# A change to a kernel

A Trainium2 kernel in raw Bass. Each change is traced through the code before it is run; then its result is given, and at the end why.

## The inputs

From the reference program:

~~~python
kernel_name = 'mk_conv_preact_d2_conv_nhwc128_r2_2c2d84'
~~~

The reference program's inputs, by name, type and shape:

~~~text
x: float32 [1, 256, 256, 64]
L0_conv_mask: float32 [1, 256, 256]
L0_conv_ln_in_w: float32 [64]
L0_conv_ln_in_b: float32 [64]
L0_conv_w_ap: float32 [64, 64]
L0_conv_b_ap: float32 [64]
L0_conv_w_ag: float32 [64, 64]
L0_conv_b_ag: float32 [64]
L0_conv_w_bp: float32 [64, 64]
L0_conv_b_bp: float32 [64]
L0_conv_w_bg: float32 [64, 64]
L0_conv_b_bg: float32 [64]
L0_conv_w_g: float32 [64, 64]
L0_conv_b_g: float32 [64]
L0_conv_w_z: float32 [64, 64]
L0_conv_b_z: float32 [64]
L0_conv_ln_out_w: float32 [64]
L0_conv_ln_out_b: float32 [64]
L1_conv_alpha_in: float32 [1]
L1_conv_beta_in: float32 [1]
L1_conv_W_la: float32 [64, 64]
L1_conv_b_la: float32 [64]
L1_conv_W_ga: float32 [64, 64]
L1_conv_b_ga: float32 [64]
L1_conv_W_lb: float32 [64, 64]
L1_conv_b_lb: float32 [64]
L1_conv_W_gb: float32 [64, 64]
L1_conv_b_gb: float32 [64]
L1_conv_alpha_o: float32 [1]
L1_conv_beta_o: float32 [1]
L1_conv_W_go: float32 [64, 64]
L1_conv_b_go: float32 [64]
L1_conv_W_lo: float32 [64, 64]
L1_conv_b_lo: float32 [64]
~~~

## The kernel

This version passes the check below. Parts that the changes do not touch are left out, as marked.

~~~python
import numpy as np
from contextlib import ExitStack
import concourse.bass as bass
from concourse import mybir
ROWS = 256
COLS = 256
CH = 64
P = 128
ROW = 2 * CH
GR = 4
NG = ROWS // GR
BANK = 512
CHUNK = 16
NQ = CH // CHUNK
LOAD_ROWS = 16
LOAD_SLOTS = 4
LG = LOAD_ROWS // GR
BR = 32
BG = BR // GR
NB = ROWS // BR
HR = 16
HG = HR // GR
HS = 4
AHEAD = 4
SPREAD_LAG = 5
TG = 16
NT = NG // TG
QW = 4 * 2 * CHUNK
W_G = NQ * QW
W_Z = W_G + ROW
W_N = W_Z + ROW
# ... lines 32 to 37 stand in the diff
V_LNW, V_LNB, V_OW, V_OB, V_AI, V_BI, V_AO, V_BO, V_N = range(9)
def build(nc, x, mask, w0, w1, bias0, bias1, vecs, consts, norm_consts, spread, ones3, out):
# ... lines 40 to 45 stand in the diff
    x_tok = x[0].rearrange("r (p q) c -> p r (q c)", q=2)
    out_tok = out[0].rearrange("r (p q) c -> p r (q c)", q=2)
    p_dram = nc.dram_tensor("p_scratch", [P, CH // 2, 2 * ROWS * 2], f32, kind="Internal").ap()
    p_blocks = p_dram.rearrange("p c (q r e) -> p (c q) (r e)", q=2, e=2)
    ctx = ExitStack()
    with ctx:
        def sb(name, cols, dt=f32):
            return ctx.enter_context(nc.sbuf_tensor(name, [P, cols], dt))
        def sem(name):
            return ctx.enter_context(nc.semaphore(name))
        XT_ALL = sb("XT_ALL", NG * BANK)
        XT = XT_ALL[:, :].rearrange("p (r n) -> p r n", n=P)
        halves = XT_ALL[:, :].bitcast(f16)
        AB = sb("AB", 2 * 2 * CHUNK * ROWS)
        CF = sb("CF", C_N)
        RAW = sb("RAW", W_N)
        EFF = sb("EFF", W_N)
        BROW = sb("BROW", ROW, bf16)
        ONES3 = sb("ONES3", P, bf16)
        MS = sb("MS", 2 * BANK)
        S1 = sb("S1", BANK)
        WK = sb("WK", 7 * BANK)
# ... lines 68 to 74 stand in the diff
            return halves[:, ds(g * (2 * BANK) + i * BANK, BANK)]
        ident = CF[:, C_ID:C_ID + P]
        group_mean = CF[:, C_GM:C_GM + P]
        ones = CF[:, C_ONES:C_ONES + P]
        bias_all = RAW[:, 0:W_Z]
        shift_all = EFF[:, W_Z:W_N]
        xs = AB[:, 0:LOAD_SLOTS * LOAD_ROWS * ROW].rearrange("p (s r m) -> p s r m", s=LOAD_SLOTS, m=ROW)
        at = LOAD_SLOTS * LOAD_ROWS * ROW
        def part(n):
            nonlocal at
            at += n
            return AB[:, at - n:at]
        zn = xs.rearrange("p s r m -> p (s r m)")[:, 0:8 * BANK].rearrange("p (s n) -> p s n", s=8)
        NCF = part(L_N)
        maskn = part(2 * COLS)
        brow0 = part(W_N)
        spread_sb = part(TG * P // 2).bitcast(bf16)
        sq = part(2 * BANK).rearrange("p (s n) -> p s n", s=2)
        ve, sd, rt, tmp = (part(BANK) for _ in range(4))
        parts3 = part(BANK // 2).bitcast(bf16)
        cs = part(P)
        wW = part(W_N)
# ... lines 97 to 102 stand in the diff
        xb = AB[:, 2 * CH * BR * 2:4 * CH * BR * 2].rearrange("p (s r m) -> p s r m", s=HS, m=ROW)
        sig = WK[:, 0:4 * 256].rearrange("p (s t k) -> p s t k", s=4, k=2 * CHUNK)
        st = WK[:, 1024:1024 + 4 * BANK].rearrange("p (s n e) -> p s n e", s=2, e=2)
        sqp = WK[:, 6 * BANK:7 * BANK]
        biased = [WK[:, 0:BANK], WK[:, BANK:2 * BANK], WK[:, 6 * BANK:7 * BANK], S1[:, :]]
        pn = WK[:, 0:2 * BANK].rearrange("p (s r m) -> p s r m", s=2, m=ROW)
        pt = WK[:, 2 * BANK:4 * BANK].rearrange("p (s n) -> p s n", s=2)
        sg = [WK[:, 4 * BANK:5 * BANK], WK[:, 5 * BANK:6 * BANK], MS[:, 0:BANK], MS[:, BANK:2 * BANK]]
        maskT = MS[:, 0:BANK].rearrange("p (q r) -> p q r", q=2)
        S2 = MS[:, BANK:2 * BANK]
        brow1 = MS[:, 0:W_N]
# ... lines 114 to 123 left out
        bn_done = sem("bn_done")
# ... lines 125 to 129 left out
        small_in = sem("small_in")
        small_out = sem("small_out")
        var_ready = sem("var_ready")
        std_ready = sem("std_ready")
        norm_ready = sem("norm_ready")
        folded = sem("folded")
# ... lines 136 to 141 stand in the diff
        zc_done = sem("zc_done")
        sq_ready = sem("sq_ready")
        mm2_done = sem("mm2_done")
        rb_zero = sem("rb_zero")
# ... lines 146 to 151 left out
        bias_added = sem("bias_added")
        prod_done_v = sem("prod_done_v")
        gate_bias_added = sem("gate_bias_added")
# ... lines 155 to 169 left out
        y_done = sem("y_done")
        xadd_done = sem("xadd_done")
        x1tr_done = sem("x1tr_done")
        x1back_done = sem("x1back_done")
# ... lines 174 to 181 stand in the diff
            if last is not None:
                last(n - 1)
        LOWS_V = [u for u in range(TG) if u % 3 == 1]
        def low_count(u):
            return NG - TG + sum(v not in LOWS_V for v in range(u + 1))
        def reached(eng, semaphore, value):
            if not isinstance(value, int) or value > 0:
                eng.wait_ge(semaphore, value)
        @block.sync
        def _(sp):
            def load_x(row, s):
                for h in range(2):
                    sp.dma_start(xs[:, s, h * LOAD_ROWS // 2:(h + 1) * LOAD_ROWS // 2, :],
                                 x_tok[:, ds(row + h * LOAD_ROWS // 2, LOAD_ROWS // 2), :]).then_inc(xs_in[s], 16)
# ... lines 196 to 207 left out
            for dst, src in ((NCF, norm_consts), (VEC[:, :], vecs), (RAW[:, :], w0),
                             (brow0[0:2, :], bias0), (spread_sb, spread), (ONES3[:, :], ones3)):
                sp.dma_start(dst, src).then_inc(consts_in, 16)
            for layer in range(2):
                if layer == 0:
                    sp.wait_ge(small_out, 4)
                    sp.dma_start(RAW[:, :], w1).then_inc(raw1_in, 16)
                def store_pair(q, pair):
# ... lines 216 to 218 left out
                    sp.wait_ge(st_ready, q * CHUNK + (2 * pair + 2 + CH * layer))
# ... lines 220 to 227 left out
                def load_rows(row, s):
                    for h in range(2):
                        sp.dma_start(xb[:, s, h * HR // 2:(h + 1) * HR // 2, :],
                                     x_tok[:, ds(row + h * HR // 2, HR // 2), :]).then_inc(xb_in[s], 16)
                def store_rows(row, s):
                    sp.dma_start(out_tok[:, ds(row, HR), :], xb[:, s]).then_inc(xb_stored[s], 16)
# ... lines 234 to 236 left out
                for pair in range(CHUNK // 2):
                    store_pair(NQ - 1, pair)
                    if layer == 0 and pair == 1:
                        sp.wait_ge(ein_done, CH * layer + CH - CHUNK + 2 * pair + 2)
                        load_rows(0, 0)
                    if pair == 3:
                        sp.wait_ge(ein_done, CH * layer + CH - CHUNK + 2 * pair + 2)
                        for s in range(2):
                            sp.wait_ge(p_stored[s], 16 * (CH // 4 * layer + (CH - CHUNK) // 4))
                    if 3 <= pair < 6:
                        load_p(0, 0, (pair - 3,))
                for s in range(2):
                    sp.wait_ge(p_stored[s], 16 * (CH // 4) * (layer + 1))
# ... lines 250 to 256 left out
                with sp.Fori(0, NB // 2 - 1) as b2:
                    for s in range(2):
                        for h in range(2):
# ... lines 260 to 264 left out
                            if layer == 0:
                                sp.wait_ge(x1tr_done, groups)
# ... lines 267 to 283 left out
        def _(pe):
            def mm(dst, lhsT, rhs, start=True, stop=True):
                return nc.tensor.matmul(dst, lhsT, rhs, start=start, stop=stop)
            pe.wait_ge(ident_in, 16)
            def transpose_loads(t4):
                for s in range(LOAD_SLOTS):
                    for u in range(LG):
# ... lines 291 to 294 left out
                        for r in range(GR):
                            last = nc.tensor.transpose(PS[:, g % 4, r * P:(r + 1) * P], xs[:, s, u * GR + r, :], ident)
                        last.then_inc(tr_done, 1)
            transpose_loads(0)
            pe.wait_ge(mask_in, 16)
            for q in range(2):
                for h in range(2):
                    src = maskn.rearrange("p (h c q) -> p h q c", h=2, q=2)[:, h, q]
                    last = nc.tensor.transpose(PS[:, 7, (2 * q + h) * P:(2 * q + h + 1) * P], src, ident)
            last.then_inc(mask_tr, 1)
# ... lines 305 to 307 left out
            def small(pairs):
                smalls[0] += 1
                pe.wait_ge(small_in, smalls[0])
                for args in pairs:
                    last = mm(*args)
                last.then_inc(small_out, 1)
            pe.wait_ge(mask_ready, 1)
            small([(PS[:, 7, 0:1], group_mean, T[:, 0:1])])
            small([(PS[:, 7, 2:3], group_mean, T[:, 3:4])])
# ... lines 317 to 319 left out
            small([(PS[:, 7, 4:5], cm, T[:, 8:9])])
            def fold_weights():
                small([(PS[:, 5, :], drop, wW[:, 0:BANK], True, False),
                       (PS[:, 5, :], lnb_col, RAW[:, 0:BANK], False, False),
                       (PS[:, 5, :], bsel, brow0[0:2, 0:BANK], False, True),
                       (PS[:, 6, 0:P], drop, wW[:, W_G:W_Z], True, False),
                       (PS[:, 6, 0:P], lnb_col, RAW[:, W_G:W_Z], False, False),
# ... lines 327 to 333 stand in the diff
                reached(pe, zn_done, t * TG + max(u - 1, 0))
                mm(PS[:, 5 + u % 2, :], spread_sb[:, u * P:(u + 1) * P], parts3).then_inc(bc_done, 1)
            def round_(t):
                spread = 0
                for u in range(TG + 1):
                    if u < TG:
                        reached(pe, sq_ready, t * TG + (u - 3))
                        mm(PS[:, u % 4, :], cs, XT[:, ds(t * (TG * GR) + u * GR, GR), :].rearrange("p r n -> p (r n)")
                           ).then_inc(mm1_done, 1)
                    if u >= 1:
                        v = u - 1
                        pe.wait_ge(sq_ready, t * TG + (v + 1))
                        if v == 0:
                            reached(pe, var_ready, t + 1)
                        s0 = L_SEL + 30 - 2 * v
                        mm(PS[0:96, 4, :], NCF[:, s0:s0 + 96], sq[:, v % 2], v == 0, v == TG - 1).then_inc(mm2_done, 1)
                    if isinstance(t, int) and t == 0:
# ... lines 351 to 357 stand in the diff
                            spread += 1
                assert spread in (0, TG)
# ... lines 360 to 369 stand in the diff
                    return mm(dst, lo, w_hi[:, ds(column, QW)], False, True)
                def project(q, g):
                    bank = PS[:, g % 4, :]
                    n = q * NG + (g - 3)
                    if layer == 0:
                        reached(pe, prod_done[0], n)
# ... lines 376 to 382 stand in the diff
                        project(q, g)
                    for g in range(AHEAD):
                        project(q + 1, g)
# ... lines 386 to 390 left out
                    for c in range(CHUNK):
                        reached(pe, free, q * CHUNK + (max(c - 3, 0) + CH * layer))
                        for jq in range(2):
                            for kq in range(2):
                                last = mm(PS[:, 4 + c % 4, jq * ROWS:(jq + 1) * ROWS],
                                          ab[:, kq, 2 * c + 1, jq::2], ab[:, kq, 2 * c, :], kq == 0, kq == 1)
                        last.then_inc(ein_done, 1)
                pe.wait_ge(folded, layer + 1)
# ... lines 399 to 407 left out
                else:
                    pe.wait_ge(brow1_in, 16)
                    small([(PS[:, 5, :], shift_all, RAW[:, 0:BANK], True, False),
# ... lines 411 to 413 left out
                           (PS[:, 6, P:2 * P], ones[0:2, :], brow1[0:2, W_Z:W_N])])
                    pe.wait_ge(biases_ready, 1)
                rounds(pe, chunk, NQ, 1 - layer)
                if layer == 1:
                    small([(PS[:, 7, 0:1], ones, T[:, 0:1])])
                    small([(PS[:, 7, 2:3], ones, T[:, 3:4])])
                w_out = (EFF if layer == 0 else RAW)[:, W_Z:W_N]
                base = NG * layer
                pe.wait_ge(free, CH * (layer + 1) if layer == 1 else CH)
                for step in range(NG + 3):
                    g = step
                    if g < NG:
                        pe.wait_ge(pn_done, base + g + 1)
                        reached(pe, pt_ready, base + g - 1)
                        for r in range(GR):
                            last = nc.tensor.transpose(PS[:, 4 + g % 2, r * P:(r + 1) * P], pn[:, g % 2, r, :], ident)
                        last.then_inc(tb_done, 1)
# ... lines 431 to 437 stand in the diff
                        pe.wait_ge(pt_ready, base + g + 1)
                        reached(pe, y_done, base + g - 1)
                        bank = PS[:, 6 + g % 2, :]
                        mm(bank, ONES3[:, :], BROW[:, :].unsqueeze(1).to_broadcast([P, GR, ROW]), True, False)
                        for r in range(GR):
                            last = mm(bank[:, r * P:(r + 1) * P], pt[:, g % 2, r * P:(r + 1) * P], w_out,
                                      False, r == GR - 1)
                        last.then_inc(z_done, 1)
                    g = step - 3
                    if layer == 0 and 0 <= g < NG:
# ... lines 448 to 454 stand in the diff
                                                       xb[:, row // HR % HS, row % HR, :], ident)
                        last.then_inc(x1tr_done, 1)
                    g = step - 1
                    if layer == 1 and 0 <= g < NG:
                        if g < 2:
                            pe.wait_ge(gate_bias_added, g + 3)
# ... lines 461 to 473 stand in the diff
                for g in range(LG * LOAD_SLOTS):
                    n = t4 * (LG * LOAD_SLOTS) + g
                    act.wait_ge(tr_done, n + 1)
                    nc.scalar.activation(XT[:, ds(n * GR, GR), :].rearrange("p r n -> p (r n)"), PS[:, g % 4, :],
                                         ACT.Copy).then_inc(xt_ready, 1)
            transposed(0)
            act.wait_ge(mask_tr, 1)
            nc.scalar.activation(maskT.rearrange("p q r -> p (q r)"), PS[:, 7, :], ACT.Copy).then_inc(mask_ready, 1)
            with act.Fori(1, ROWS // LOAD_ROWS // LOAD_SLOTS) as t4:
                transposed(t4)
            def root(n, dst, src):
                act.wait_ge(var_ready, n)
                nc.scalar.activation(dst, src, ACT.Sqrt).then_inc(std_ready, 1)
            root(1, T[:, 5:6], T[:, 4:5])
            act.wait_ge(norm_ready, 1)
            def centred(t):
                for u in range(TG):
                    n = t * TG + u
                    act.wait_ge(mm1_done, n + 1)
                    nc.scalar.activation(XT[:, ds(n * GR, GR), :].rearrange("p r n -> p (r n)"), PS[:, u % 4, :],
                                         ACT.Identity, bias=T[:, 15:16], scale=CF[:, C_NE0:C_NE0 + 1]
                                         ).then_inc(zc_done, 1)
# ... lines 496 to 501 stand in the diff
                centred(t)
            for u in range(TG):
                n = NG - TG + u
                act.wait_ge(zn_done, n + 1)
                nc.scalar.activation(half(n, 0), zn[:, u % 8], ACT.Copy).then_inc(hi_done, 1)
            for layer in range(2):
                base = NQ * NG * layer
                def gates(q, g4):
                    for u in range(4):
                        n = q * NG + (g4 * 4 + u)
                        if layer == 0:
                            act.wait_ge(proj_done[0], n + 1)
                            reached(act, prod_done[0], n - 3)
                            nc.scalar.activation(
                                sig[:, u], PS[:, u, :].rearrange("p (t k) -> p t k", k=4 * CHUNK)[:, :, 0:2 * CHUNK],
                                ACT.Sigmoid, scale=T[:, 22:23]).then_inc(sig_done, 1)
                        else:
                            act.wait_ge(bias_added, n + 1)
                            tile = biased[u].rearrange("p (t k) -> p t k", k=4 * CHUNK)[:, :, 0:2 * CHUNK]
                            nc.scalar.activation(tile, tile, ACT.Sigmoid).then_inc(sig_done, 1)
                def chunk(q, last=False):
# ... lines 523 to 526 left out
                    for c in range(CHUNK):
                        s = (c // 2) % 2
                        act.wait_ge(ein_done, q * CHUNK + (c + 1 + CH * layer))
# ... lines 530 to 532 left out
                        nc.scalar.activation(st[:, s, :, c % 2], PS[:, 4 + c % 4, :], ACT.Copy).then_inc(st_ready, 1)
# ... lines 534 to 544 left out
                for s in range(2):
                    act.wait_ge(p_stored[s], 16 * (CH // 4) * (layer + 1))
                def finish_steps(g0, n_steps, lo):
                    for k in range(n_steps):
                        g = g0 + k
                        if lo[0] <= k < lo[1]:
                            act.wait_ge(tb_done, g + (1 + base))
                            reached(act, z_done, g + (base - 1))
                            if layer == 1:
                                nc.scalar.activation(pt[:, k % 2], PS[:, 4 + k % 2, :], ACT.Identity,
                                                     bias=T[:, 8:9], scale=T[:, 6:7]).then_inc(pt_ready, 1)
                            else:
                                nc.scalar.activation(pt[:, k % 2], PS[:, 4 + k % 2, :], ACT.Copy
                                                     ).then_inc(pt_ready, 1)
                                ahead = isinstance(g, int) and g < AHEAD
                                if ahead:
                                    act.wait_ge(proj_done[0], NQ * NG + g + 1)
                                else:
                                    act.wait_ge(g_done, g - (AHEAD - 1))
                                reached(act, xadd_done, g - 3)
                                nc.scalar.activation(sg[k % 4], PS[:, k if ahead else k % 2, :], ACT.Sigmoid,
                                                     scale=T[:, 22:23]).then_inc(sg_done, 1)
                        if layer == 1 and lo[2] <= k < lo[3]:
                            act.wait_ge(gate_bias_added, g)
                            tile = sg[(k - 1) % 4]
                            nc.scalar.activation(tile, tile, ACT.Sigmoid).then_inc(sg_done, 1)
# ... lines 571 to 578 stand in the diff
                    finish_steps(i * 16, 16, (0, 16, 0, 16))
                finish_steps(NG, first, (0, 0, 0, first))
                if layer == 0:
                    root(NT + 3, T[:, 5:6], T[:, 4:5])
                    root(NT + 4, T[:, 17:18], T[:, 16:17])
        @block.gpsimd
        def _(pool):
            def low(n, u):
                pool.wait_ge(hi_done, n + 1)
                nc.gpsimd.tensor_tensor(half(n, 1), zn[:, u % 8], half(n, 0), ALU.subtract).then_inc(lo_done, 1)
# ... lines 589 to 602 left out
            with pool.Fori(0, NB // 2) as b2:
                for s in range(HS):
                    pool.wait_ge(xb_in[s], b2 * 32 + 32)
                    for u in range(HG):
# ... lines 607 to 609 left out
                        nc.gpsimd.tensor_tensor(rows, rows, sg[g % 4], ALU.add).then_inc(xadd_done, 1)
# ... lines 611 to 617 left out
            with pool.Fori(0, NQ) as q:
                pool.wait_ge(ein_done, q * CHUNK + CH)
# ... lines 620 to 623 left out
        def _(dve):
            steps = [0]
            counts = {"small": 0}
            def step(ins):
                steps[0] += 1
                ins.then_inc(dve_step, 1)
                dve.wait_ge(dve_step, steps[0])
            def answer():
                counts["small"] += 1
                dve.wait_ge(small_out, counts["small"])
            def col(i):
                return T[:, i:i + 1]
            V = nc.vector
            def final(ins, semaphore, value):
                ins.then_inc(semaphore, 1)
                dve.wait_ge(semaphore, value)
            def rsqrt(dst, var, std, n, tmp_):
                dve.wait_ge(std_ready, n)
                step(V.reciprocal(dst, std))
                step(V.scalar_tensor_tensor(tmp_, dst, -0.5, dst, ALU.mult, ALU.mult))
                step(V.tensor_tensor(tmp_, tmp_, var, ALU.mult))
                return V.scalar_tensor_tensor(dst, tmp_, 1.5, dst, ALU.add, ALU.mult)
            def group_norm(n):
                V.bn_aggr(T[:, 0:2], REC[:, :]).then_inc(small_in, 1)
                answer()
                step(V.tensor_copy(col(2), PS[:, 7, 0:1]))
                step(V.tensor_tensor(col(7), col(0), col(2), ALU.subtract))
                V.scalar_tensor_tensor(col(3), col(7), col(7), col(1), ALU.mult, ALU.add).then_inc(small_in, 1)
                answer()
# ... lines 653 to 658 stand in the diff
                step(V.tensor_tensor(spare, src, spare_bf, ALU.subtract))
                step(V.tensor_copy(dst[32:33, :], spare[32:33, :]))
                step(V.tensor_copy(spare_bf, spare))
                step(V.tensor_tensor(spare, spare, spare_bf, ALU.subtract))
                done(V.tensor_copy(dst[64:65, :], spare[64:65, :]))
# ... lines 664 to 667 left out
            def record(t4):
                for g in range(LG * LOAD_SLOTS):
                    n = t4 * (LG * LOAD_SLOTS) + g
                    dve.wait_ge(xt_ready, n + 1)
                    V.bn_stats(REC[:, ds(n * 6, 6)], XT[:, ds(n * GR, GR), :].rearrange("p r n -> p (r n)")
                               ).then_inc(bn_done, 1)
            with dve.Fori(0, ROWS // LOAD_ROWS // LOAD_SLOTS) as t4:
                record(t4)
            dve.wait_ge(bn_done, NG)
            group_norm(1)
            dve.wait_ge(consts_in, 16 * N_CONSTS)
            V.tensor_scalar(cs, NCF[:, L_CM:L_CM + P], col(6), None, ALU.mult).then_inc(small_in, 1)
            answer()
            step(V.tensor_copy(col(14), PS[:, 7, 4:5]))
            final(V.scalar_tensor_tensor(col(15), col(14), CF[:, C_NE0:C_NE0 + 1], CF[:, C_E0:C_E0 + 1],
                                         ALU.mult, ALU.add), norm_ready, 1)
            step(V.tensor_scalar(wW[:, 0:W_Z], RAW[:, 0:W_Z], VEC[:, V_LNW:V_LNW + 1], None, ALU.mult))
            step(V.tensor_scalar(wW[:, W_Z:W_N], RAW[:, W_Z:W_N], VEC[:, V_OW:V_OW + 1], None, ALU.mult))
            step(V.tensor_scalar(lnb_col, NCF[:, L_ECOL:L_ECOL + P], VEC[:, V_LNB:V_LNB + 1], None, ALU.mult))
            V.tensor_scalar(lnb_all, ones, VEC[:, V_OB:V_OB + 1], None, ALU.mult).then_inc(small_in, 1)
            answer()
            w_all = wW[:, 0:W_Z]
# ... lines 690 to 702 stand in the diff
            step(V.tensor_tensor(w_lo, w_all, w_hi, ALU.subtract))
            split3(BROW[:, :], PS[:, 6, 2 * P:3 * P], lambda ins: final(ins, folded, 1))
            def normalise(t, last=False):
                dve.wait_ge(mm2_done, t * TG + TG)
                V.tensor_scalar(ve[0:96, :], PS[0:96, 4, :], EPS, None, ALU.add).then_inc(var_ready, 1)
                dve.wait_ge(std_ready, t + 2)
                r, w = rt[0:96, :], tmp[0:96, :]
                chain(t, V.reciprocal(r, sd[0:96, :]))
                chain(t, V.scalar_tensor_tensor(w, r, -0.5, r, ALU.mult, ALU.mult))
                chain(t, V.tensor_tensor(w, w, ve[0:96, :], ALU.mult))
                chain(t, V.scalar_tensor_tensor(r, w, 1.5, r, ALU.add, ALU.mult))
                reached(dve, bc_done, t * TG)
                chain(t, V.tensor_copy(parts3[0:96, :], r))
                chain(t, V.tensor_tensor(r[32:64, :], r[32:64, :], parts3[32:64, :], ALU.subtract))
                chain(t, V.tensor_tensor(r[64:96, :], r[64:96, :], parts3[64:96, :], ALU.subtract))
# ... lines 718 to 742 left out
            def low(u):
                n = NG - TG + u
                dve.wait_ge(hi_done, n + 1)
                V.tensor_tensor(half(n, 1), zn[:, u % 8], half(n, 0), ALU.subtract).then_inc(lo_done_v, 1)
            def high(n, slot):
                dve.wait_ge(zn_done, n + 1)
                V.tensor_copy(half(n, 0), zn[:, slot]).then_inc(hi_done, 1)
# ... lines 750 to 752 left out
                made[0] += 1
                ins.then_inc(dve_chain, 1)
                dve.wait_ge(dve_chain, t * CHAIN + made[0])
            def normalise_round(t, last=False):
# ... lines 757 to 763 stand in the diff
                        n = q * NG + (g4 * 4 + u)
                        dve.wait_ge(msk_done, n + 1)
                        v = PS[:, u, :].rearrange("p (r q k) -> p q k r", q=2, k=4 * CHUNK)
                        w = sig[:, u].rearrange("p (r q) k -> p q k r", q=2)
                        V.tensor_tensor(ab[:, :, :, ds(g4 * (4 * GR) + u * GR, GR)], v[:, :, 2 * CHUNK:4 * CHUNK, :],
                                        w, ALU.mult).then_inc(prod_done[0], 1)
                def fourth_product(q, g4):
                    dve.wait_ge(sig_done, q * NG + (g4 * 4 + (4 + NQ * NG)))
                    v = biased[3].rearrange("p (r q k) -> p q k r", q=2, k=4 * CHUNK)
                    V.tensor_tensor(ab[:, :, :, ds(g4 * (4 * GR) + 3 * GR, GR)], v[:, :, 2 * CHUNK:4 * CHUNK, :],
                                    v[:, :, 0:2 * CHUNK, :], ALU.mult).then_inc(prod_done_v, 1)
                def add_biases(q, g4, before=None):
                    for u in range(4):
# ... lines 777 to 779 left out
                        dve.wait_ge(proj_done[1], n + 1)
                        if u < 3:
                            reached(dve, prod_done[1], q * (NG // 4 * 3) + (g4 * 3 + (u - 2)))
# ... lines 783 to 791 stand in the diff
                            products(q, g4)
                    else:
                        with dve.Fori(1, NG // 4) as g4:
                            add_biases(q, g4, (q, g4 - 1))
                        if not last:
# ... lines 797 to 799 left out
                    for c in range(CHUNK):
                        s = (c // 2) % 2
                        dve.wait_ge(st_ready, q * CHUNK + (c + 1 + CH * layer))
                        if layer == 0:
                            reached(dve, acc_done, q * CHUNK + c)
                            V.tensor_tensor(S1[:, :], S1[:, :], st[:, s, :, c % 2], ALU.add).then_inc(s1_done, 1)
                            dve.wait_ge(sqp_ready, q * CHUNK + (c + 1))
                            dve.wait_ge(s1_done, q * CHUNK + (c + 1))
                            V.tensor_tensor(S2, S2, sqp, ALU.add).then_inc(acc_done, 1)
                        else:
                            V.bn_stats(REC[:, ds((q * CHUNK + c) * 6, 6)], st[:, s, :, c % 2]).then_inc(acc_done, 1)
# ... lines 811 to 817 left out
                dve.wait_ge(acc_done, CH * (layer + 1))
                if layer == 0:
# ... lines 820 to 822 left out
                    V.tensor_scalar(var, var, 0.0, EPS, ALU.max, ALU.add).then_inc(var_ready, 1)
                    dve.wait_ge(std_ready, NT + 2)
# ... lines 825 to 833 left out
                else:
                    V.bn_aggr(T[:, 0:2], REC[:, :]).then_inc(small_in, 1)
# ... lines 836 to 838 left out
                    V.scalar_tensor_tensor(col(3), col(7), col(7), col(1), ALU.mult, ALU.add).then_inc(small_in, 1)
                    answer()
                    V.tensor_scalar(col(4), PS[:, 7, 2:3], 1.0 / P, EPS, ALU.mult, ALU.add).then_inc(var_ready, 1)
# ... lines 842 to 845 left out
                    for s in range(2):
                        dve.wait_ge(p_stored[s], 16 * (CH // 4) * 2)
                base = NG * layer
                def finish_steps(g0, n_steps, lo):
                    for k in range(n_steps):
                        g = g0 + k
                        if lo[0] <= k < lo[1]:
# ... lines 853 to 855 left out
                            reached(dve, tb_done, g + (base - 1))
                            for q in range(2):
                                src = ptb[:, s].rearrange("p (c q) (r e) -> p q c r e", q=2, e=2)
                                dst = pn[:, k % 2].rearrange("p r (q c e) -> p q c r e", q=2, e=2)
                                tile = src[:, q, :, u * GR:(u + 1) * GR, :]
                                if layer == 0:
                                    rs = rstd2[:, q, ds(g * GR, GR)].unsqueeze(1).unsqueeze(3)
                                    ins = V.tensor_tensor(dst[:, q], tile, rs.to_broadcast([P, CH // 2, GR, 2]),
                                                          ALU.mult)
                                else:
                                    ins = V.tensor_copy(dst[:, q], tile)
# ... lines 867 to 872 stand in the diff
                            else:
                                gates = (g - 1,)
                            for h in gates:
                                ahead = isinstance(h, int) and h < AHEAD
                                place = h if ahead else (k - 1)
                                if ahead:
                                    dve.wait_ge(proj_done[1], NQ * NG + h + 1)
                                else:
# ... lines 881 to 889 stand in the diff
                            dve.wait_ge(sg_done, h + (1 + base))
                            tile = sg[(k + 2) % 4]
                            V.tensor_tensor(tile, PS[:, 6 + k % 2, :], tile, ALU.mult).then_inc(y_done, 1)
                            if layer == 1:
                                if (k - 2) % HG == 0:
                                    reached(dve, xb_stored[(k - 2) // HG % HS], g - 2 - (k - 2) % 16)
                                dve.wait_ge(x1back_done, h + 1)
                                dve.wait_ge(y_done, h + (1 + base))
                                rows = xb[:, (k - 2) // HG % HS, (k - 2) % HG * GR:((k - 2) % HG + 1) * GR, :]
# ... lines 899 to 913 stand in the diff
                    group_norm(NT + 3)
                    step(V.tensor_tensor(col(9), col(0), col(6), ALU.mult))
                    step(V.tensor_tensor(col(10), col(9), col(8), ALU.add))
                    step(V.tensor_tensor(col(11), col(6), col(6), ALU.mult))
                    step(V.tensor_tensor(col(11), col(11), col(1), ALU.mult))
                    V.scalar_tensor_tensor(col(11), col(10), col(10), col(11), ALU.mult, ALU.add).then_inc(small_in, 1)
                    answer()
                    step(V.tensor_scalar(T[:, 18:20], PS[:, 7, 4:6], 1.0 / P, None, ALU.mult))
                    step(V.scalar_tensor_tensor(col(7), col(18), col(18), col(19), ALU.mult, ALU.subtract))
                    V.tensor_scalar(col(16), col(7), -1.0, EPS, ALU.mult, ALU.add).then_inc(var_ready, 1)
                    step(rsqrt(col(13), col(16), col(17), NT + 4, col(7)))
                    step(V.tensor_tensor(col(13), col(13), VEC[:, V_AI:V_AI + 1], ALU.mult))
# ... lines 926 to 932 stand in the diff
                    step(V.tensor_copy(bias_all[:, W_G:W_Z], PS[:, 6, 0:P]))
                    split3(BROW[:, :], PS[:, 6, P:2 * P], lambda ins: final(ins, biases_ready, 1))
    return nc
def shape_constants():
    k = np.arange(P)
    par, c = k // CH, k % CH
# ... lines 939 to 947 left out
    norm[:, L_CM:L_CM + P] = eye - same / CH
    norm[:, L_DROP:L_DROP + P] = (eye - (same & (c[:, None] == 0))) * (c[None, :] != 0)
    for part in range(3):
# ... lines 951 to 955 left out
    for part in range(3):
# ... lines 957 to 963 left out
def kernel(**inputs):
# ... lines 965 to 1003 left out
    args = [nc.dram_tensor(n, v.shape, mybir.dt.from_np(v.dtype), kind="ExternalInput").ap()
# ... lines 1005 to 1009 left out
~~~

## The check

Each version is built for the chip and then run in the instruction-level simulator with its race detector on. The run must end, and the outputs must be finite and agree with the reference within bounds. A version can fail by a data race, a semaphore race, a deadlock, NaN or inf, wrong values, a read of memory that it has not written, or a refusal by the build. The simulator fills memory that was never written with NaN and refuses most reads of bytes that still belong to an earlier tile. The race detector takes semaphore waits and drains, with what follows from them, as order. Queue order serves between TensorE's matmuls and transposes, except in the row-tile case below; on another engine it does not order a compute instruction's write after an earlier compute instruction's read, whatever the distance. It also counts as data races, when nothing orders them, two engines on one PSUM bank and 32-partition quadrant, reads included; two matmuls from different row tiles of one tiling mode into one bank and quadrant; and two Pool instructions in which different Q7 cores both read or both write the same 16 partitions, the cores being counted from each operand's start partition. A wait on an engine's compute instruction covers its earlier compute instructions. Most reads of SBUF or PSUM bytes last written under another tensor's name are refused, padding included.

## Change 1, to the kernel above

~~~diff
--- before.py
+++ after.py
@@ -32,6 +32,7 @@
 EPS = 1e-5
 Z_SCALE = 2.0 ** 8
 W_TOP = 2.0 ** 13
+X_TOP = 2.0 ** 15
 SEL = 32 * 2 + 2 + 2 * (TG - 1) + 30
 C_ID, C_GM, C_ONES, C_E0, C_NE0, C_N = 0, 128, 256, 384, 385, 386
 L_CM, L_DROP, L_SEL, L_ECOL, L_BSEL, L_N = 0, 128, 256, 384, 512, 640
@@ -40,6 +41,7 @@
     f32 = mybir.dt.float32
     bf16 = mybir.dt.bfloat16
     f16 = mybir.dt.float16
+    i32 = mybir.dt.int32
     ALU = mybir.AluOpType
     ACT = mybir.ActivationFunctionType
     ds = bass.ds
@@ -68,7 +70,8 @@
         REC = sb("REC", 6 * NG)
         rows_tmp = sb("rows_tmp", 2 * ROWS // 4)
         VEC = sb("VEC", V_N)
-        T = sb("T", 24)
+        T = sb("T", 32)
+        unscale = sb("unscale", P, bf16)
         PS = ctx.enter_context(nc.psum_tensor("PS", [P, 8, BANK], f32))
         w_hi, w_lo = (EFF[:, 0:W_Z].bitcast(f16)[:, i * W_Z:(i + 1) * W_Z] for i in range(2))
         def half(g, i):
@@ -97,6 +100,7 @@
         lnb_col = part(P)
         lnb_all = part(P)
         diag = part(P)
+        out_sq = part(P)
         assert at <= 2 * 2 * CHUNK * ROWS
         ab = AB[:, :].rearrange("p (q k r) -> p q k r", q=2, r=ROWS)
         ptb = AB[:, 0:2 * CH * BR * 2].rearrange("p (s m n) -> p s m n", s=2, n=2 * BR)
@@ -136,6 +140,9 @@
         hi_done = sem("hi_done")
         lo_done = sem("lo_done")
         lo_done_v = sem("lo_done_v")
+        bound_ready = sem("bound_ready")
+        bound_root = sem("bound_root")
+        x1split_done = sem("x1split_done")
         biases_ready = sem("biases_ready")
         weights_ready = sem("weights_ready")
         mm1_done = sem("mm1_done")
@@ -174,8 +181,8 @@
         x1t_ready = sem("x1t_ready")
         N_CONSTS = 6
         block = ctx.enter_context(nc.Block())
-        def rounds(eng, body, n, peeled, last=None):
-            for i in range(peeled):
+        def rounds(eng, body, n, peeled, last=None, done=0):
+            for i in range(done, peeled):
                 body(i)
             with eng.Fori(peeled, n if last is None else n - 1) as i:
                 body(i)
@@ -327,7 +334,9 @@
                        (PS[:, 6, 0:P], bsel, brow0[0:2, W_G:W_Z], False, True),
                        (PS[:, 6, P:2 * P], cm, wW[:, W_Z:W_N]),
                        (PS[:, 6, 2 * P:3 * P], lnb_all, RAW[:, W_Z:W_N], True, False),
-                       (PS[:, 6, 2 * P:3 * P], ones[0:2, :], brow0[0:2, W_Z:W_N], False, True)])
+                       (PS[:, 6, 2 * P:3 * P], ones[0:2, :], brow0[0:2, W_Z:W_N], False, True),
+                       (PS[:, 6, 3 * P:3 * P + 1], RAW[:, W_Z:W_N], VEC[:, V_OB:V_OB + 1], True, False),
+                       (PS[:, 6, 3 * P:3 * P + 1], brow0[0:2, W_Z:W_N], ones[0:2, 0:1], False, True)])
             def spread_rstd(t, u):
                 if u == 0:
                     pe.wait_ge(rb_ready, t + 1)
@@ -351,7 +360,8 @@
                         if u == SPREAD_LAG:
                             fold_weights()
                         if u == 2 * SPREAD_LAG:
-                            small([(PS[:, 7, P:2 * P], ones, diag)])
+                            small([(PS[:, 7, P:2 * P], ones, diag),
+                                   (PS[:, 7, 2 * P:2 * P + 1], out_sq, ones[:, 0:1])])
                     elif SPREAD_LAG <= u < TG:
                         for _ in range(1 if (u - SPREAD_LAG) % 2 or u == TG - 1 else 2):
                             spread_rstd(t - 1, spread)
@@ -360,10 +370,8 @@
             rounds(pe, round_, NT, 2)
             for layer in range(2):
                 free = sqp_ready if layer == 0 else st_ready
-                def rows_times(bank, g, r, layer, column):
+                def rows_times(bank, g, r, column):
                     dst = bank[:, r * QW:(r + 1) * QW]
-                    if layer == 1:
-                        return mm(dst, XT[:, g * GR + r, :], EFF[:, ds(column, QW)])
                     hi, lo = (half(g, i)[:, r * P:(r + 1) * P] for i in range(2))
                     mm(dst, hi, w_hi[:, ds(column, QW)], True, False)
                     mm(dst, hi, w_lo[:, ds(column, QW)], False, False)
@@ -376,7 +384,7 @@
                     else:
                         reached(pe, bias_added, n)
                     for r in range(GR):
-                        last = rows_times(bank, g, r, layer, q * QW)
+                        last = rows_times(bank, g, r, q * QW)
                     last.then_inc(proj_done[layer], 1)
                 def chunk(q):
                     for g in range(AHEAD, NG):
@@ -431,7 +439,7 @@
                     if AHEAD <= g < NG:
                         pe.wait_ge(sg_done if layer == 0 else gate_bias_added, g - 1)
                         for r in range(GR):
-                            last = rows_times(PS[:, g % 2, :], g, r, layer, W_G)
+                            last = rows_times(PS[:, g % 2, :], g, r, W_G)
                         last.then_inc(g_done, 1)
                     g = step - 1
                     if 0 <= g < NG:
@@ -448,7 +456,7 @@
                         pe.wait_ge(xadd_done, g + 1)
                         if g < 2:
                             pe.wait_ge(sg_done, g + 3)
-                        reached(pe, x1t_ready, g - 1)
+                        reached(pe, x1split_done, g - 1)
                         for r in range(GR):
                             row = g * GR + r
                             last = nc.tensor.transpose(PS[:, 2 + g % 2, r * P:(r + 1) * P],
@@ -461,13 +469,16 @@
                         else:
                             pe.wait_ge(xadd_done, base + g - 1)
                         for r in range(GR):
-                            last = nc.tensor.transpose(PS[:, 2 + g % 2, r * P:(r + 1) * P], XT[:, g * GR + r, :], ident)
+                            dst = PS[:, 2 + g % 2, r * P:(r + 1) * P]
+                            mm(dst, half(g, 0)[:, r * P:(r + 1) * P], unscale[:, :], True, False)
+                            last = mm(dst, half(g, 1)[:, r * P:(r + 1) * P], unscale[:, :], False, True)
                         last.then_inc(x1back_done, 1)
                 if layer == 0:
-                    pe.wait_ge(x1t_ready, NG)
+                    pe.wait_ge(x1split_done, NG)
                     small([(PS[:, 7, 0:1], group_mean, T[:, 0:1])])
                     small([(PS[:, 7, 2:3], group_mean, T[:, 3:4])])
                     small([(PS[:, 7, 4:6], ones, T[:, 10:12])])
+                    small([(PS[:, 7, P:2 * P], ones, diag)])
         @block.scalar
         def _(act):
             def transposed(t4):
@@ -496,6 +507,9 @@
                     reached(act, mm2_done, n - 1)
                     nc.scalar.activation(sq[:, u % 2], PS[:, u % 4, :], ACT.Square, bias=T[:, 14:15]
                                          ).then_inc(sq_ready, 1)
+                if isinstance(t, int):
+                    act.wait_ge(bound_ready, 1)
+                    nc.scalar.activation(T[:, 23:24], T[:, 24:25], ACT.Sqrt).then_inc(bound_root, 1)
                 root(t + 2, sd[0:96, :], ve[0:96, :])
             centred(0)
             with act.Fori(1, NT) as t:
@@ -571,8 +585,8 @@
                         if layer == 0 and lo[2] <= k < lo[3]:
                             h = g - 4
                             act.wait_ge(x1tr_done, h + 1)
-                            nc.scalar.activation(XT[:, ds(h * GR, GR), :].rearrange("p r n -> p (r n)"),
-                                                 PS[:, 2 + k % 2, :], ACT.Copy).then_inc(x1t_ready, 1)
+                            nc.scalar.activation(half(h, 0), PS[:, 2 + k % 2, :], ACT.Identity, scale=T[:, 25:26]
+                                                 ).then_inc(x1t_ready, 1)
                 first = 4 if layer == 0 else 1
                 finish_steps(0, 16, (0, 16, first, 16))
                 with act.Fori(1, NG // 16) as i:
@@ -653,6 +667,15 @@
                 V.tensor_scalar(col(4), PS[:, 7, 2:3], EPS, None, ALU.add).then_inc(var_ready, 1)
                 step(rsqrt(col(6), col(4), col(5), n, col(7)))
                 step(V.scalar_tensor_tensor(col(8), col(2), -1.0, col(6), ALU.mult, ALU.mult))
+            def largest_weight():
+                step(V.tensor_reduce(col(20), wW[:, 0:W_Z], mybir.AxisListType.X, ALU.max, apply_absolute_value=True))
+                V.tensor_scalar(diag, ident, col(20), None, ALU.mult).then_inc(small_in, 1)
+                answer()
+                step(V.tensor_reduce(col(20), PS[:, 7, P:2 * P], mybir.AxisListType.X, ALU.max))
+                step(V.tensor_scalar(col(20), col(20), 1e-30, None, ALU.max))
+                step(V.reciprocal(col(21), col(20)))
+            def power_of_two(dst, src):
+                return V.tensor_scalar(dst.bitcast(i32), src.bitcast(i32), 0x7F800000, None, ALU.bitwise_and)
             def split3(dst, src, done):
                 step(V.tensor_copy(dst[0:1, :], src[0:1, :]))
                 step(V.tensor_copy(spare_bf, src))
@@ -690,13 +713,15 @@
             step(V.tensor_copy(wW[:, 0:BANK], PS[:, 5, :]))
             step(V.tensor_copy(wW[:, W_G:W_Z], PS[:, 6, 0:P]))
             step(V.tensor_copy(EFF[:, W_Z:W_N], PS[:, 6, P:2 * P]))
-            step(V.tensor_reduce(col(20), w_all, mybir.AxisListType.X, ALU.max, apply_absolute_value=True))
-            V.tensor_scalar(diag, ident, col(20), None, ALU.mult).then_inc(small_in, 1)
-            answer()
-            step(V.tensor_reduce(col(20), PS[:, 7, P:2 * P], mybir.AxisListType.X, ALU.max))
-            step(V.tensor_scalar(col(20), col(20), 1e-30, None, ALU.max))
-            step(V.reciprocal(col(21), col(20)))
+            step(V.tensor_tensor(out_sq, EFF[:, W_Z:W_N], EFF[:, W_Z:W_N], ALU.mult))
+            largest_weight()
             step(V.tensor_scalar(col(22), col(20), 1.0 / (W_TOP * Z_SCALE), None, ALU.mult))
+            step(V.scalar_tensor_tensor(col(24), col(0), col(0), col(1), ALU.mult, ALU.add))
+            step(V.tensor_scalar(col(24), col(24), float(ROWS * P), None, ALU.mult))
+            step(V.scalar_tensor_tensor(col(24), PS[:, 7, 2 * P:2 * P + 1], float(CH), col(24), ALU.mult, ALU.add))
+            step(V.tensor_copy(col(26), PS[:, 6, 3 * P:3 * P + 1]))
+            step(V.scalar_tensor_tensor(col(24), col(26), col(26), col(24), ALU.mult, ALU.add))
+            V.tensor_scalar(col(24), col(24), 3.0, 1e-20, ALU.mult, ALU.add).then_inc(bound_ready, 1)
             step(V.tensor_scalar(MS[:, 0:BANK], MS[:, 0:BANK], col(22), None, ALU.mult))
             step(V.tensor_scalar(w_all, w_all, col(21), W_TOP, ALU.mult, ALU.mult))
             step(V.tensor_copy(w_hi, w_all))
@@ -757,7 +782,16 @@
                 made[0] = 0
                 normalise(t, last)
                 assert made[0] == CHAIN
-            rounds(dve, normalise_round, NT, 1, lambda t: normalise_round(t, last=True))
+            normalise_round(0)
+            dve.wait_ge(bound_root, 1)
+            step(V.tensor_scalar(col(26), col(23), 1.0 / X_TOP, None, ALU.mult))
+            step(power_of_two(col(24), col(26)))
+            step(V.tensor_scalar(col(24), col(24), 2.0, None, ALU.mult))
+            step(V.reciprocal(col(26), col(24)))
+            step(V.tensor_scalar(col(26), col(26), 1.25, None, ALU.mult))
+            step(power_of_two(col(25), col(26)))
+            step(V.tensor_scalar(unscale[:, :], ident, col(24), None, ALU.mult))
+            rounds(dve, normalise_round, NT, 1, lambda t: normalise_round(t, last=True), done=1)
             for layer in range(2):
                 def products(q, g4):
                     for u in range(4):
@@ -783,9 +817,9 @@
                         else:
                             reached(dve, prod_done_v, q * (NG // 4) + g4)
                         bias = bias_all[:, ds(q * QW, QW)].unsqueeze(1).to_broadcast([P, GR, QW])
-                        V.tensor_tensor(biased[u].rearrange("p (r m) -> p r m", m=QW),
-                                        PS[:, u, :].rearrange("p (r m) -> p r m", m=QW), bias, ALU.add
-                                        ).then_inc(bias_added, 1)
+                        V.scalar_tensor_tensor(biased[u].rearrange("p (r m) -> p r m", m=QW),
+                                               PS[:, u, :].rearrange("p (r m) -> p r m", m=QW), col(28), bias,
+                                               ALU.mult, ALU.add).then_inc(bias_added, 1)
                 def chunk(q, last=False):
                     if layer == 0:
                         with dve.Fori(0, NG // 4) as g4:
@@ -867,6 +901,8 @@
                             ins.then_inc(pn_done, 1)
                             if layer == 0 and isinstance(g0, int) and g0 == 0 and k in (3, 6, 9):
                                 step(rstd_rows(k // 3))
+                        if layer == 0:
+                            split(k, g, lo)
                         if layer == 1 and lo[4] <= k < lo[5]:
                             if isinstance(g, int) and g <= AHEAD:
                                 gates = range(AHEAD) if g == 1 else ()
@@ -881,9 +917,10 @@
                                     dve.wait_ge(g_done, h + (1 + NG - 2 * AHEAD))
                                     reached(dve, xadd_done, h + (base - 3))
                                 bias = bias_all[:, W_G:W_Z].unsqueeze(1).to_broadcast([P, GR, ROW])
-                                V.tensor_tensor(sg[place % 4].rearrange("p (r m) -> p r m", m=ROW),
-                                                PS[:, h if ahead else place % 2, :].rearrange("p (r m) -> p r m", m=ROW),
-                                                bias, ALU.add).then_inc(gate_bias_added, 1)
+                                V.scalar_tensor_tensor(
+                                    sg[place % 4].rearrange("p (r m) -> p r m", m=ROW),
+                                    PS[:, h if ahead else place % 2, :].rearrange("p (r m) -> p r m", m=ROW),
+                                    col(28), bias, ALU.mult, ALU.add).then_inc(gate_bias_added, 1)
                         if lo[2] <= k < lo[3]:
                             h = g - 2
                             dve.wait_ge(z_done, h + (1 + base))
@@ -899,15 +936,20 @@
                                 V.tensor_tensor(rows.rearrange("p r m -> p (r m)"), PS[:, 2 + k % 2, :], tile, ALU.add
                                                 ).then_inc(xadd_done, 1)
                         if layer == 0 and lo[4] <= k < lo[5]:
-                            h = g - 5
-                            dve.wait_ge(x1t_ready, h + 1)
-                            V.bn_stats(REC[:, ds(h * 6, 6)], XT[:, ds(h * GR, GR), :].rearrange("p r n -> p (r n)")
-                                       ).then_inc(bn_done, 1)
-                third = 5 if layer == 0 else 1
-                finish_steps(0, 16, (0, 16, 2, 16, third, 16))
+                            h = g - 4
+                            dve.wait_ge(x1tr_done, h + 1)
+                            V.bn_stats(REC[:, ds(h * 6, 6)], PS[:, 2 + k % 2, :]).then_inc(bn_done, 1)
+                def split(k, g, lo):
+                    if lo[6] <= k < lo[7]:
+                        h = g - 5
+                        dve.wait_ge(x1t_ready, h + 1)
+                        V.scalar_tensor_tensor(half(h, 1), PS[:, 2 + (k + 1) % 2, :], col(25), half(h, 0),
+                                               ALU.mult, ALU.subtract).then_inc(x1split_done, 1)
+                third = 4 if layer == 0 else 1
+                finish_steps(0, 16, (0, 16, 2, 16, third, 16, 5, 16))
                 with dve.Fori(1, NG // 16) as i:
-                    finish_steps(i * 16, 16, (0, 16, 0, 16, 0, 16))
-                finish_steps(NG, 5, (0, 0, 0, 2, 0, third))
+                    finish_steps(i * 16, 16, (0, 16, 0, 16, 0, 16, 0, 16))
+                finish_steps(NG, 5, (0, 0, 0, 2, 0, third, 0, 5))
                 if layer == 0:
                     dve.wait_ge(bn_done, 2 * NG)
                     dve.wait_ge(raw1_in, 16)
@@ -926,7 +968,13 @@
                     step(V.tensor_tensor(col(6), col(6), col(13), ALU.mult))
                     step(V.tensor_tensor(col(8), col(8), col(18), ALU.subtract))
                     step(V.scalar_tensor_tensor(col(8), col(8), col(13), VEC[:, V_BI:V_BI + 1], ALU.mult, ALU.add))
-                    final(V.tensor_scalar(EFF[:, 0:W_Z], RAW[:, 0:W_Z], col(6), None, ALU.mult), folded, 2)
+                    step(V.tensor_tensor(col(27), col(6), col(24), ALU.mult))
+                    step(V.tensor_scalar(w_all, RAW[:, 0:W_Z], col(27), None, ALU.mult))
+                    largest_weight()
+                    step(V.tensor_scalar(w_all, w_all, col(21), W_TOP, ALU.mult, ALU.mult))
+                    step(V.tensor_copy(w_hi, w_all))
+                    final(V.tensor_tensor(w_lo, w_all, w_hi, ALU.subtract), folded, 2)
+                    step(V.tensor_scalar(col(28), col(20), 1.0 / W_TOP, None, ALU.mult))
                     V.tensor_scalar(shift_all, ones, col(8), None, ALU.mult).then_inc(small_in, 1)
                     answer()
                     step(V.tensor_copy(bias_all[:, 0:BANK], PS[:, 5, :]))
~~~

### Trace

1. Hunks in order.
- X_TOP and i32 are new.
- T grows from 24 to 32 columns, and `unscale` [P,128] bf16 is new.
- `out_sq` is a 128-column part of AB.
- Semaphores bound_ready, bound_root and x1split_done are new.
- `rounds` takes `done`.
- fold_weights gains two matmuls into bank 6, column 384. The diag small gains one into bank 7, column 256.
- rows_times uses the fp16 halves in both layers.
- The PE x1 transpose now waits on x1split_done.
- x1back becomes matmuls with `unscale`. Layer 0 ends with one more small.
- ACT takes a bound root, and writes half(h,0) in place of XT.
- DVE gains largest_weight, power_of_two, the bound, the scale columns 24 to 28 and `split`. bn_stats now reads PSUM banks 2/3.

2. SBUF per partition in bytes.
- XT_ALL is 64·512·4 = 131072 and AB is 16384·4 = 65536, together 196608.
- CF 1544, RAW 3072 and EFF 3072 give 204296. BROW and ONES3 at 256 each give 204808.
- MS 4096, S1 2048 and WK 14336 give 225288.
- REC 1536, rows_tmp 512, VEC 36, T 128 and unscale 256 give 227756.
- 224 KiB is 229376, which leaves 1620. The old total of 227468 is already above 208 KiB and built, so the smaller limit does not apply here. The growth is 288 bytes.

3. AB parts.
- `at` starts at 4·16·128 = 8192. NCF ends at 8832, maskn at 9344, brow0 at 10112, spread at 11136, sq at 12160, the four banks at 14208, parts3 at 14464 and cs at 14592.
- wW ends at 15360, lnb_col at 15488, lnb_all at 15616, diag at 15744 and out_sq at 15872. This is below 16384, so the assert holds.

4. First-round smalls.
- PE at t=0 issues fold_weights at u=5 and the diag small at u=10. DVE answers the first, writes out_sq through `step`, then writes diag with `small_in`. The counts stay paired.
- The new operands RAW, VEC (waited by consts_in), brow0 and ones are written before that.
- The column-384 group starts in bank 6 after the earlier groups there have stopped. The start clears bits, not data, so the finished sums stay.

5. Does the bound deadlock?
- ACT centred(0) waits bound_ready, which DVE raises after the diag answer. ACT reaches that wait after its 16 steps, so PE can reach u=10.
- ACT then raises bound_root and does root(2). DVE normalise(0) waits std_ready 2 and only later waits bound_root. No cycle appears.
- power_of_two is bitwise on int32 with a raw immediate. The Trainium skill, on scalar operands, says that an immediate is a raw pattern in bit-vector mode. col(24) and col(25) are written before layer 0 reads them.

6. Layer-0 finish handshake, g = 20, middle trip.
- PE step 20 transposes group 17 into bank 3 after `reached(pe, x1split_done, g - 1)` = 16, that is, split of group 15.
- DVE does split of 15 at step 20, before its y and bn_stats, after x1t_ready 16.
- ACT raises x1t_ready 16 for group 15 at its step 19, needing x1tr_done 16 from PE step 18. DVE pn at step 20 comes before split. No cycle.
- Overwrite of bank 3: bn_stats of 15 ran at DVE step 19, before split of 15, so PE's wait covers it too.

7. Is each reader of banks 2/3 apart from the other engine's reader? ACT at step k, group h = g − 4:
- `act.wait_ge(x1tr_done, h + 1)` then an activation reading `PS[:, 2 + k % 2, :]`.
- DVE at the same step has `h = g - 4`, `dve.wait_ge(x1tr_done, h + 1)`, then `V.bn_stats(..., PS[:, 2 + k % 2, :])`.
- For g = 4 both wait x1tr_done 1 and both read bank 2, all partitions. The same holds at g = 20 (group 16, bank 2) and at the tail g = 67 (group 63, bank 3).

8. Does another wait place ACT's read before bn_stats at g = 20?
- DVE's split waits x1t_ready 16, which is group 15, not 16.
- DVE's y waits sg_done 19, the sigmoid of ACT step 18; ACT's read of group 16 comes at ACT step 20.
- z_done 19 comes from PE step 19, whose pt_ready wait is at most 19, ACT step 18.
- x1tr_done 17 comes from PE step 19, and its sg and pt waits also reach no further than ACT step 18.
- Nothing DVE has seen covers ACT step 20.

9. Does another wait place bn_stats before ACT's read?
- ACT step 20 waits tb_done 21. PE transposes 20 after pn_done 21, which DVE raises at step 20 before its bn_stats.
- z_done 19, g_done 17 and xadd_done 17 reach DVE work no later than y of step 18 or 19.
- x1split_done, the only count after bn_stats of 16, is raised at DVE step 21.
- So neither order is given.

10. Consequence. The Trainium skill's PSUM page says that ScalarE-read with VectorE-read on one bank and quadrant raises the collision. The check counts reads against reads as a data race. Before the change DVE read XT after x1t_ready, so only ACT read these banks. The pair now occurs for all 64 groups.

11. The split's own read. It reads bank 2 + (k+1)%2 for h = g − 5, and g − 5 has parity k+1, so the bank is right. ACT's read of that group is complete by x1t_ready h+1. PE refills the bank only after x1split_done. This read is clean.

12. Layer-1 preparation.
- wW at 14592 lies under xb slot 3 (14336 to 16384). bn_done 128 on DVE follows all x1tr_done, which follow the pool adds, so the x1 rows there have been read. The lines around SP's layer-0 loads are left out, so a further load cannot be judged.
- The added PE small after `T[:, 10:12]` pairs with largest_weight; shift_all comes after it.
- col(28) is written before the biases_ready chain, and DVE itself uses it later.

13. x1back multiplies fp16 halves by bf16 `unscale`, a power of two exact in bf16. Both are two-byte operands. The Trainium skill does not say whether the two formats may be mixed.

14. Weighing. The strongest finding is step 7: ACT's Identity read and DVE's bn_stats read of one bank are released by the same x1tr_done count, with no order either way. It is met in layer 0's finish at group 0, ahead of anything in layer 1. The mixed-format matmul is a lesser doubt about the build. The forecast is a data race on PSUM banks 2/3.

Verdict before the run: it fails with a data race (chance of passing: 5 in 100).

### Result

The version failed with a data race.

~~~text
PsumBankConflict: PSUM bank conflict (core 0): Activation READ(PS) and the earlier DVE READ(PS) both use PSUM bank 2, partitions 0-31, and nothing orders them: the earlier instruction is DVE instruction #693 and engine Activation is only synchronized with DVE instructions through #691.
Prior Instruction I-12530 : DVE BNStats wait:S[x1tr_done]>=1 out=[dt.float32@REC_set:[[384, 128], [1, 6]]] in=[dt.float32@PS_set+1024:[[4096, 128], [1, 512]]]  update:S[bn_done]++1
Current Instruction I-9849 : ACT Activation wait:S[x1tr_done]>=1 out=[dt.float16@XT_ALL_set:[[65536, 128], [1, 512]]] in=[dt.float32@PS_set+1024:[[4096, 128], [1, 512]], 0, dt.float32@T_set+25:[[32, 128], [1, 1]], 0] func=ActivationFunctionType.Identity  update:S[x1t_ready]++1
~~~

## Trying a fix

Step 7 of the trace found it: the message's Activation I-9849 and BNStats I-12530 are its first case, group 0 in bank 2, both released by `x1tr_done` 1. DVE instruction #693 lies beyond #691, the last one Activation is synchronized with.

~~~diff
--- before.py
+++ after.py
@@ -938,5 +938,5 @@
                         if layer == 0 and lo[4] <= k < lo[5]:
                             h = g - 4
-                            dve.wait_ge(x1tr_done, h + 1)
+                            dve.wait_ge(x1t_ready, h + 1)
                             V.bn_stats(REC[:, ds(h * 6, 6)], PS[:, 2 + k % 2, :]).then_inc(bn_done, 1)
                 def split(k, g, lo):
~~~

`x1t_ready` h+1 places every bn_stats after ACT's read of that group. PE still refills after `x1split_done`, raised later on DVE. The new wait makes DVE step g need ACT step g, which needs only `pn_done` g+1, raised earlier in DVE step g, and older counts, so no cycle appears. The fp16 by bf16 matmul and the new scaling remain unproved risks, though they look consistent. Chance of passing: 82 in 100.

The patched version passed the check.

The patch cures the fault: DVE's bn_stats now follows ACT's read of the same group by a real wait. It makes DVE wait for ACT's read, and the bank does not allow the two reads to overlap anyway. The `x1t_ready` wait in `split` now repeats one that DVE has already passed, and it does no harm. The pass also accepts the fp16 by bf16 matmuls and the new scaling in the simulator; the patched version was not run on a chip. The try's claim of no cycle rests partly on lines that are left out, such as Pool's waits before the adds that raise `xadd_done`; the pass shows that the run ends.

## Why change 1 failed

The deciding rule is that two engines on one PSUM bank and quadrant conflict unless something orders them, reads included; the check and the Trainium skill's PSUM page both state it. The earlier kernel took bn_stats from `XT` in SBUF after `x1t_ready`, so these lines left the bank to ACT's read alone. A chip would be harmed whenever the reads overlap: that page measured ScalarE-read with VectorE-read raising `PSUM_COLLISION` and mostly returning wrong data.

The trace in hindsight. The forecast before the run was right. Step 7 decided it, and steps 8 and 9 showed that neither order follows. Step 9 is false in "x1split_done, the only count after bn_stats of 16": bn_stats itself raises bn_done (to 81 for group 16), and pn_done 22 at DVE step 21 also follows it. ACT waits on neither before its read at step 20, so the conclusion stands. Step 9 also places g_done 17 too early: PE raises it in step 20, after its wait for pn_done 21, so it reaches DVE's pn of step 20, which is still before bn_stats of 16. The patched version keeps the mixed fp16 and bf16 matmuls doubted in step 13, so the build and the simulator accept them; the chip's view stays open. Step 12 left SP's unprinted loads open; the pass shows no race there in the simulator.

To carry over. When a change moves a consumer from an SBUF copy back to the PSUM bank, check that it is ordered against every read and write of that bank by another engine in the same 32-partition quadrants; a shared wait on the producer does not order two readers.
